# A change to a kernel

A Trainium2 kernel in Tile for eight cores. Each change is traced through the code before it is run; then its result is given, and at the end why.

## The inputs

From the reference program:

~~~python
kernel_name = 'mk_adj_preln_d2_adj_r2_510ff8'
~~~

The reference program's inputs, by name, type and shape, before any split over the cores:

~~~text
x: bfloat16 [4096, 128]
adj: bfloat16 [4096, 4096]
L0_gnn_t: bfloat16 [1]
L0_gnn_alpha: bfloat16 [1]
L0_gnn_W: bfloat16 [128, 128]
L0_gnn_b: bfloat16 [128]
L1_gnn_W1: bfloat16 [128, 128]
L1_gnn_b1: bfloat16 [128]
L1_gnn_W2: bfloat16 [128, 128]
L1_gnn_b2: bfloat16 [128]
~~~

## The kernel

This version passes the check below.

~~~python
from concourse import mybir, bass
from concourse.masks import make_identity
AF = mybir.ActivationFunctionType
ALU = mybir.AluOpType
AX = mybir.AxisListType
BF = mybir.dt.bfloat16
F32 = mybir.dt.float32
F16 = mybir.dt.float16
U32 = mybir.dt.uint32
I32 = mybir.dt.int32
GROUPS = [list(range(8))]
OFF = 2.0 ** -10
AG = "R p f -> S p R f"
def input_shard_spec():
    rows = (("core_a", "core_b", "hbm"), None)
    return {"adj": rows, "x": rows}
ENG = mybir.EngineType
def kernel(tc, ins, outs):
    nc = tc.nc
    with tc.sbuf_pool(name="sb", bufs=1) as sb, tc.psum_pool(name="ps", bufs=1) as ps:
        with tc.manual_schedule(engines={ENG.PE, ENG.DVE, ENG.Activation, ENG.Pool, ENG.SP}):
            body(tc, nc, sb, ps, ins, outs)
def body(tc, nc, sb, ps, ins, outs):
    A, x, out = ins["adj"][:, :], ins["x"][:, :], outs[0][:, :]
    hd = nc.dram_tensor("uw_table", [4096, 128], BF)
    drow = nc.dram_tensor("d_row", [512], F32)
    krow = nc.dram_tensor("k_row", [3, 512], F32)
    nc.scalar.preload_act_table_set("natural_log_exp_and_others")
    def big(dt=F32, n=512):
        return ps.tile([128, n], dt, name="bank", bufs=8)
    def sm(shape, dt=F32):
        return ps.tile(shape, dt, name="bank", bufs=8)
    def T(name, shape, dt=F32, **kw):
        return sb.tile(shape, dt, name=name, **kw)
    xs = T("xs", [128, 4, 128], BF)
    an = [T(f"an{t}", [128, 4096], BF, tag=f"an{t}") for t in range(4)]
    Av = A.rearrange("(p t) c -> p t c", t=4)
    wl = T("wl", [128, 3, 128], BF)
    al = T("al", [128, 1], BF)
    b1r = T("b1r", [1, 128], BF)
    bb = T("bb", [128, 2, 128], BF)
    nc.sync.dma_start(out=xs[:], in_=x.rearrange("(p t) c -> p t c", t=4))
    nc.scalar.dma_start(out=wl[:, 0, :], in_=ins["L0_gnn_W"][:, :])
    nc.scalar.dma_start(out=al[:], in_=ins["L0_gnn_alpha"][:].partition_broadcast(128))
    def load(t, h):
        nc.sync.dma_start(out=an[t][:, h * 2048:(h + 1) * 2048], in_=Av[:, t, h * 2048:(h + 1) * 2048])
    load(0, 0)
    load(0, 1)
    load(1, 0)
    identb = T("identb", [128, 128], BF)
    make_identity(nc, identb[:])
    identh = T("identh", [128, 128], F16)
    make_identity(nc, identh[:])
    warm = T("warm", [128, 512], BF)
    nc.vector.memset(warm[:], 0.0)
    def heat(n):
        pwm = big(F32, 512)
        for i in range(n):
            nc.tensor.matmul(pwm[:], lhsT=warm[:, 0:128], rhs=warm[:], start=True, stop=True)
    heat(8)
    eps5 = T("eps5", [128, 1])
    nc.vector.memset(eps5[:], 1e-5)
    eps10 = T("eps10", [128, 1])
    nc.vector.memset(eps10[:], 1e-10)
    noff = T("noff", [128, 1])
    nc.vector.memset(noff[:], -OFF)
    nhalf = T("nhalf", [128, 2])
    nc.vector.memset(nhalf[:], -0.5)
    ones = T("ones", [128, 128])
    nc.vector.memset(ones[:], 1.0)
    onesh = T("onesh", [128, 256], F16)
    nc.vector.memset(onesh[:], 1.0)
    pk = [T(f"pk{b}", [128, 4096]) for b in range(2)]
    def index_half(b, h):
        nc.gpsimd.iota(pk[b][:, h * 2048:(h + 1) * 2048].bitcast(I32), pattern=[[512, 8], [1, 2], [4, 128]], base=2 * h, channel_multiplier=0)
    icki = T("icki", [128, 32], I32)
    nc.gpsimd.iota(icki[:], pattern=[[1, 4], [512, 8]], base=0, channel_multiplier=0)
    ipki = T("ipki", [128, 128], I32)
    nc.gpsimd.iota(ipki[:], pattern=[[4, 128]], base=0, channel_multiplier=0)
    ngi = T("ngi", [2, 1], I32)
    nc.gpsimd.iota(ngi[:], pattern=[[1, 1]], base=0, channel_multiplier=-1)
    ick = T("ick", [128, 32])
    nc.gpsimd.tensor_copy(ick[:], icki[:])
    ipk = T("ipk", [128, 128], F16)
    nc.gpsimd.tensor_copy(ipk[:], ipki[:])
    p4i = T("p4i", [128, 1], I32)
    nc.gpsimd.iota(p4i[:], pattern=[[0, 1]], base=0, channel_multiplier=4)
    p4, np4 = T("p4", [128, 1]), T("np4", [128, 1])
    nc.gpsimd.tensor_copy(p4[:], p4i[:])
    nc.gpsimd.tensor_scalar(np4[:], p4[:], -1.0, None, ALU.mult)
    ng = T("ng", [2, 1])
    nc.gpsimd.tensor_copy(ng[:], ngi[:])
    index_half(0, 0)
    junk2 = T("junk2", [128, 2048], BF)
    augall = [T(f"augall{h}", [128, 8, 256], F16) for h in range(2)]
    st = T("st0", [128, 4, 6])
    mv = T("mv0", [128, 4, 2])
    rstd = T("rstd0", [128, 4])
    hc = T("hc", [128, 4, 128])
    h1 = T("h1", [128, 4, 128], F16)
    pw0 = sm([128, 128], BF)
    nc.tensor.transpose(pw0[:], wl[:, 0, :], identb[:])
    wt = T("wt", [128, 128], BF)
    for t in range(4):
        nc.vector.bn_stats(st[:, t, :], xs[:, t, :])
    for t in range(4):
        nc.vector.bn_aggr(mv[:, t, :], st[:, t, :])
    nc.scalar.activation(rstd[:], mv[:, :, 1], AF.Ln, bias=eps5[:, 0:1])
    nc.scalar.activation(rstd[:], rstd[:], AF.Exp, scale=-0.5)
    nc.scalar.copy(wt[:], pw0[:])
    for t in range(4):
        nc.vector.tensor_scalar(hc[:, t, :], xs[:, t, :], mv[:, t, 0:1], 0.0, ALU.subtract, ALU.max)
    for t in range(4):
        if t < 3:
            nc.vector.tensor_scalar(h1[:, t, :], hc[:, t, :], rstd[:, t:t + 1], None, ALU.mult)
        else:
            nc.scalar.activation(h1[:, t, :], hc[:, t, :], AF.Copy, scale=rstd[:, t:t + 1])
    af = T("af", [128, 1])
    oma = T("oma", [128, 1])
    at = [T(f"at{c}", [128, 8, 512], BF) for c in range(4)]
    def transposes(t, h):
        a4 = an[t][:, h * 2048:(h + 1) * 2048].rearrange("p (r q s) -> p r s q", q=128, s=4)
        pts = []
        for part in range(2):
            pt = big(BF, 1024)
            for c in range(8):
                nc.tensor.transpose(pt[:, c * 128:(c + 1) * 128], a4[:, part * 2 + c // 4, c % 4, :], identb[:])
            pts.append(pt[:].rearrange("p (c i) -> p c i", i=128))
        return pts
    def evac(eng, t, h, pv, part):
        dst = at[h * 2 + part][:, :, t * 128:(t + 1) * 128]
        src = pv[part]
        if eng == "A":
            nc.scalar.copy(dst, src)
        else:
            nc.vector.tensor_copy(dst, src)
    def both(t, h, e0="A", e1="V"):
        pv = transposes(t, h)
        evac(e0, t, h, pv, 0)
        evac(e1, t, h, pv, 1)
    pht = sm([128, 512], F16)
    pg = sm([128, 512])
    hT = T("hT", [128, 512], F16)
    ga = [T(f"ga{e}", [128, 256], F16) for e in range(2)]
    gb = T("gb", [128, 512], F16)
    gall = T("gall", [128, 2, 8, 256], F16)
    rs2h = T("rs2h", [128, 4, 2])
    junk = T("junk", [128, 2048], BF)
    def rowsum(t, h):
        nc.vector.tensor_scalar(junk[:], an[t][:, h * 2048:(h + 1) * 2048], 1.0, None, ALU.mult, ALU.add, accum_out=rs2h[:, t, h:h + 1])
    def rowsum_act(t, h):
        nc.scalar.activation(junk2[:], an[t][:, h * 2048:(h + 1) * 2048], AF.Copy, accum_out=rs2h[:, t, h:h + 1])
    with tc.collective(replica_groups=GROUPS, shared_outs=[gall[:, 0], gall[:, 1]], sems=2) as cc:
        def gpart(e):
            for t in (2 * e, 2 * e + 1):
                nc.tensor.matmul(pg[:, t * 128:(t + 1) * 128], lhsT=hT[:, t * 128:(t + 1) * 128], rhs=wt[:], start=True, stop=True)
            c = slice(e * 256, e * 256 + 256)
            nc.vector.tensor_scalar(ga[e][:], pg[:, c], af[:, 0:1], None, ALU.mult)
            n = cc.remote_dma_broadcast_einops(gall[:, e], ga[e][:], remote_sem=cc.sems[e], repeat=AG)
            cc.wait_inc(cc.sems[e], n, acquire=[gall[:, e]])
        for t in range(2):
            nc.tensor.transpose(pht[:, t * 128:(t + 1) * 128], h1[:, t, :], identh[:])
        nc.vector.tensor_copy(hT[:, 0:256], pht[:, 0:256])
        for t in range(2, 4):
            nc.tensor.transpose(pht[:, t * 128:(t + 1) * 128], h1[:, t, :], identh[:])
        nc.scalar.copy(hT[:, 256:512], pht[:, 256:512])
        nc.vector.tensor_copy(af[:], al[:])
        nc.vector.tensor_scalar(oma[:], af[:], -1.0, 1.0, ALU.mult, ALU.add)
        gpart(0)
        nc.vector.tensor_copy(an[1][0:1, 2048:2050], ga[0][0:1, 0:2])
        load(1, 1)
        gpart(1)
        nc.vector.tensor_copy(an[2][0:1, 0:2], ga[1][0:1, 0:2])
    load(2, 0)
    load(2, 1)
    nc.sync.dma_start(out=bb[:, 0, :], in_=ins["L0_gnn_b"][:].partition_broadcast(128))
    load(3, 0)
    load(3, 1)
    nc.sync.dma_start(out=b1r[:], in_=ins["L1_gnn_b1"][:].unsqueeze(0))
    nc.sync.dma_start(out=wl[:, 1, :], in_=ins["L1_gnn_W1"][:, :])
    nc.sync.dma_start(out=wl[:, 2, :], in_=ins["L1_gnn_W2"][:, :])
    nc.sync.dma_start(out=bb[:, 1, :], in_=ins["L1_gnn_b2"][:].partition_broadcast(128))
    index_half(1, 0)
    index_half(0, 1)
    index_half(1, 1)
    for h in range(2):
        nc.gpsimd.memset(augall[h][:], 0.0)
    nc.scalar.activation(gb[:], pg[:], AF.Copy, scale=oma[:, 0:1])
    rowsum(0, 0)
    both(0, 0)
    both(0, 1)
    rowsum(0, 1)
    both(1, 0)
    rs = T("rs", [128, 4])
    dv = T("dv", [128, 4])
    lnr = T("lnr", [128, 4])
    inv = T("inv", [128, 4])
    x1 = T("x1", [128, 4, 128])
    u = [T(f"u{t}", [128, 128], BF) for t in range(4)]
    uall = [T(f"uall{t}", [128, 8, 128], BF) for t in range(4)]
    py = [None] * 4
    rstd1 = [T(f"rs1{t}", [128, 1]) for t in range(4)]
    c1 = [T(f"c1{t}", [128, 128]) for t in range(4)]
    def degrees(a, b):
        deg, eq = T(f"deg{a}", [128, b - a]), T(f"eq{a}", [128, b - a])
        nc.vector.tensor_tensor(rs[:, a:b], rs2h[:, a:b, 0], rs2h[:, a:b, 1], ALU.add)
        nc.scalar.activation(lnr[:, a:b], rs[:, a:b], AF.Ln)
        nc.scalar.activation(dv[:, a:b], lnr[:, a:b], AF.Exp, scale=-0.5)
        nc.vector.tensor_scalar(deg[:], rs[:, a:b], af[:, 0:1], oma[:, 0:1], ALU.mult, ALU.add)
        nc.vector.tensor_scalar(eq[:], deg[:], 0.0, None, ALU.is_equal)
        nc.vector.tensor_tensor(deg[:], deg[:], eq[:], ALU.add)
        nc.vector.reciprocal(deg[:], deg[:])
        nc.vector.tensor_tensor(inv[:, a:b], deg[:], eq[:], ALU.subtract)
    def product1(t, e):
        if e == 0:
            py[t] = sm([128, 128])
            nc.tensor.matmul(py[t][:], lhsT=identh[:], rhs=gb[:, t * 128:(t + 1) * 128], start=True, stop=False)
        for r in range(8):
            for o in range(2):
                nc.tensor.matmul(py[t][:], lhsT=at[r // 2][:, r % 2 * 4 + e * 2 + o, t * 128:(t + 1) * 128], rhs=gall[:, e, r, o * 128:(o + 1) * 128], start=False, stop=e == 1 and r == 7 and o == 1)
    def norm_a(t):
        tmp, mv, st = T(f"tmp{t}", [128, 128]), T(f"mv1{t}", [128, 2]), T(f"st1{t}", [128, 6])
        nc.vector.scalar_tensor_tensor(tmp[:], py[t][:], inv[:, t:t + 1], bb[:, 0, :], ALU.mult, ALU.add)
        nc.vector.scalar_tensor_tensor(x1[:, t, :], tmp[:], 0.0, xs[:, t, :], ALU.max, ALU.add)
        nc.vector.bn_stats(st[:], x1[:, t, :])
        nc.vector.bn_aggr(mv[:], st[:])
        nc.scalar.activation(rstd1[t][:], mv[:, 1:2], AF.Ln, bias=eps5[:, 0:1])
        nc.scalar.activation(rstd1[t][:], rstd1[t][:], AF.Exp, scale=-0.5)
        nc.vector.tensor_scalar(c1[t][:], x1[:, t, :], mv[:, 0:1], 0.0, ALU.subtract, ALU.max)
    def norm_b(t):
        nc.vector.tensor_scalar(u[t][:], c1[t][:], rstd1[t][:, 0:1], dv[:, t:t + 1], ALU.mult, ALU.mult)
    z = [T(f"z{h}", [128, 256], F16) for h in range(2)]
    nsq = T("nsq", [128, 4])
    aug = [T(f"aug{h}", [2, 256], F16) for h in range(2)]
    zall = [T(f"zall{h}", [128, 8, 256], F16) for h in range(2)]
    hv = hd[:, :].rearrange("(r p s) f -> p r (s f)", r=8, s=4)
    outs1 = [v[:] for v in uall + zall + augall] + [hv]
    x1b = T("x1b", [128, 4, 128])
    hl = T("hl", [128, 4])
    S = T("S", [128, 4, 4])
    ssum, lns, d2v = T("ssum", [128, 4]), T("lns", [128, 4]), T("d2v", [128, 4])
    g = T("g", [128, 16, 128], BF)
    m16 = [T(f"m16{t}", [128, 16]) for t in range(4)]
    m8 = T("m8", [128, 4, 8])
    idx = T("idx", [128, 4, 4], U32)
    d2 = T("d2", [128, 4, 4])
    mh = m8[:].rearrange("p t n -> p (t n)").bitcast(F16).rearrange("p (t n two) -> p t n two", t=4, two=2)
    ki = T("ki", [128, 4, 2, 4], U32)
    kf = T("kf", [128, 4, 2, 4])
    on = T("on", [128, 4, 128], F16)
    kbc = [T(f"kbc{t}", [128, 512]) for t in range(3)]
    oc = T("oc", [128, 16, 32])
    q = [T(f"q{t}", [128, 1]) for t in range(4)]
    qu = [T(f"qu{s}", [128, 128], BF) for s in range(4)]
    qp = [T(f"qp{s}", [128, 8, 1]) for s in range(4)]
    q16 = T("q16", [128, 32], F16)
    fin = [T(f"fin{h}", [128, 256], BF) for h in range(2)]
    def unit(h, t, wa=None, wb=None):
        fill(h, t, wa, wb)
        pick(h, t)
    def pick(h, t):
        nc.vector.max(m16[t][:, h * 8:(h + 1) * 8], pk[t % 2][:, h * 2048:(h + 1) * 2048])
    def fill(h, t, wa=None, wb=None):
        zf = zall[h][:].rearrange("p r i -> p (r i)")
        gf = augall[h][:].rearrange("p r i -> p (r i)")
        b = t % 2
        kv = pk[b][:].bitcast(F16).rearrange("p (n two) -> p n two", two=2)
        zown = z[t // 2][:, (t % 2) * 128:(t % 2 + 1) * 128]
        for m in range(2):
            pd = [big(), big()]
            for e in range(2):
                c = (2 * m + e) * 512
                nc.tensor.matmul(pd[e][:], lhsT=zown, rhs=zf[:, c:c + 512], start=True, stop=False)
            for e in range(2):
                c, w0 = (2 * m + e) * 512, 64 * e
                nc.tensor.matmul(pd[e][:], lhsT=onesh[w0:w0 + 64, 0:128], rhs=gf[w0:w0 + 64, c:c + 512], start=False, stop=True, tile_position=(w0, 0))
            for e in range(2):
                o = h * 2048 + (2 * m + e) * 512
                nc.scalar.activation(kv[:, o:o + 512, 1], pd[e][:], AF.Identity, bias=nsq[:, t:t + 1], scale=2.0)
            for f in (wa, wb)[m] or ():
                weight_step(*f)
    def top4(t):
        nc.vector.max(m8[:, t, :], m16[t][:])
    def index(t):
        low = m8[:, t, 0:4].bitcast(U32)
        nc.vector.tensor_single_scalar(idx[:, t, :], low, 0xFFFF, ALU.bitwise_and)
        nc.vector.tensor_single_scalar(ki[:, t, 0, :], low, 0x1FC, ALU.bitwise_and)
        nc.vector.tensor_single_scalar(ki[:, t, 1, :], low, 0xE03, ALU.bitwise_and)
    def weight_step(t, i):
        v = d2[:, t, :]
        if i == 0:
            nc.scalar.activation(v, mh[:, t, 0:4, 1], AF.Relu, bias=noff[:, 0:1], scale=-1.0)
        elif i == 1:
            nc.scalar.activation(v, v, AF.Ln, bias=eps10[:, 0:1])
        elif i == 2:
            nc.scalar.activation(v, v, AF.Exp, scale=0.5)
        elif i == 3:
            nc.scalar.activation(S[:, t, :], v, AF.Exp, scale=-0.5, accum_out=ssum[:, t:t + 1])
        elif i == 4:
            nc.scalar.activation(lns[:, t:t + 1], ssum[:, t:t + 1], AF.Ln, bias=rs[:, t:t + 1])
        else:
            nc.scalar.activation(q[t][:], lns[:, t:t + 1], AF.Exp, bias=hl[:, t:t + 1], scale=-0.5)
    def float_index(t):
        nc.vector.tensor_copy(kf[:, t], ki[:, t])
        if t < 3:
            nc.sync.dma_start(out=krow[t].rearrange("(k p) -> p k", p=128), in_=kf[:, t, 0, :])
            nc.sync.dma_start(out=kbc[t][:], in_=krow[t].partition_broadcast(128))
    def gather(t, k):
        nc.gpsimd.indirect_dma_start(out=g[:, t * 4 + k, :], out_offset=None, in_=hd[:, :], in_offset=bass.IndirectOffsetOnAxis(ap=idx[:, t, k:k + 1], axis=0))
    def partition_hot(t):
        o = oh[:, t * 4:(t + 1) * 4, :].rearrange("p k i -> p (k i)")
        if t < 2:
            nc.scalar.activation(kbc[t][:], kbc[t][:], AF.Square, bias=np4[:, 0:1])
            nc.scalar.activation(o, kbc[t][:], AF.Relu, bias=ones[:, 0:1], scale=-1.0)
        else:
            nc.vector.tensor_scalar(o, kbc[t][:], p4[:, 0:1], None, ALU.is_equal)
    def chunk_hot():
        k4 = [128, 4, 4, 32]
        o = oc[:].rearrange("p (t k) c -> p t k c", t=4)
        nc.vector.tensor_tensor(o, ick[:].unsqueeze(1).unsqueeze(1).to_broadcast(k4), kf[:, :, 1, :].unsqueeze(3).to_broadcast(k4), ALU.is_equal)
        nc.vector.tensor_tensor(o, o, S[:].unsqueeze(3).to_broadcast(k4), ALU.mult)
    def hots(t):
        for k in range(4):
            nc.vector.tensor_scalar(on[:, k, :], ipk[:], kf[:, t, 0, k:k + 1], None, ALU.is_equal)
    def turn(t):
        po = big(F16, 512)
        for k in range(4):
            nc.tensor.transpose(po[:, k * 128:(k + 1) * 128], on[:, k, :], identh[:])
        nc.scalar.copy(oh[:, t * 4:(t + 1) * 4, :], po[:].rearrange("p (k i) -> p k i", i=128))
    dbc = T("dbc", [128, 512])
    with tc.collective(replica_groups=GROUPS, shared_outs=outs1, sems=9) as cc:
        def send(dst, src, k):
            n = cc.remote_dma_broadcast_einops(dst, src, remote_sem=cc.sems[k], repeat=AG)
            cc.wait_inc(cc.sems[k], n, acquire=[dst])
        product1(0, 0)
        both(1, 1)
        product1(0, 1)
        rowsum_act(2, 0)
        rowsum(1, 0)
        rowsum(1, 1)
        degrees(0, 2)
        both(2, 0)
        rowsum_act(2, 1)
        norm_a(0)
        both(2, 1)
        norm_b(0)
        send(uall[0][:], u[0][:], 0)
        product1(1, 0)
        product1(1, 1)
        norm_a(1)
        both(3, 0)
        norm_b(1)
        send(uall[1][:], u[1][:], 1)
        both(3, 1, "A", "A")
        rowsum(3, 0)
        rowsum(3, 1)
        degrees(2, 4)
        nc.sync.dma_start(out=drow[:].rearrange("(t p) -> p t", p=128), in_=dv[:])
        nc.sync.dma_start(out=dbc[:], in_=drow[:].partition_broadcast(128))
        product1(2, 0)
        product1(2, 1)
        norm_a(2)
        norm_b(2)
        send(uall[2][:], u[2][:], 2)
        product1(3, 0)
        product1(3, 1)
        norm_a(3)
        norm_b(3)
        send(uall[3][:], u[3][:], 3)
        pz = [big(F32, 256) for h in range(2)]
        def pass2(s, h, r0=0, r1=8):
            for r in range(r0, r1):
                nc.tensor.matmul(pz[h][:], lhsT=uall[s][:, r, :], rhs=at[r // 2][:, r % 2 * 4 + s, h * 256:(h + 1) * 256], start=s == 0 and r == 0, stop=s == 3 and r == 7)
        pass2(0, 0)
        pass2(1, 0)
        pass2(0, 1)
        pass2(2, 0)
        put = sm([128, 512], BF)
        for t in range(4):
            nc.tensor.transpose(put[:, t * 128:(t + 1) * 128], u[t][:], identb[:])
        uT = T("uT", [128, 512], BF)
        nc.vector.tensor_copy(uT[:], put[:])
        pass2(1, 1)
        puw = sm([128, 512])
        for t in range(4):
            nc.tensor.matmul(puw[:, t * 128:(t + 1) * 128], lhsT=uT[:, t * 128:(t + 1) * 128], rhs=wl[:, 2, :], start=True, stop=True)
        uw = T("uw", [128, 512], BF)
        nc.scalar.copy(uw[:], puw[:])
        pz1, zsq, pq2 = [None] * 2, [None] * 2, [None] * 2
        def zbias(h):
            pz1[h] = sm([128, 256])
            nc.tensor.matmul(pz1[h][:], lhsT=b1r[:], rhs=onesh[0:1, :], start=True, stop=False)
        def za(h):
            z0 = T(f"z0{h}", [128, 256], F16)
            nc.vector.tensor_tensor(z0[:], pz[h][:], dbc[:, h * 256:(h + 1) * 256], ALU.mult)
            return z0
        def zw(h, z0):
            nc.tensor.matmul(pz1[h][:], lhsT=wl[:, 1, :], rhs=z0[:], start=False, stop=True)
        def zb(h):
            zt = T(f"zt{h}", [128, 256])
            nc.scalar.mul(zt[:], pz1[h][:], 0.1)
            nc.vector.tensor_tensor(z[h][:], pz1[h][:], zt[:], ALU.max)
            zsq[h] = T(f"zsq{h}", [128, 256])
            nc.scalar.activation(zsq[h][:], z[h][:], AF.Square)
            send(zall[h][:], z[h][:], 4 + h)
        def zn(h):
            pq2[h] = sm([128, 512])
            nc.tensor.matmul(pq2[h][0:2, 0:256], lhsT=nhalf[:], rhs=zsq[h][:], start=True, stop=True)
        def zc(h):
            H = T(f"H{h}", [2, 256], F16)
            nc.vector.tensor_copy(H[:], pq2[h][0:2, 0:256])
            nc.vector.scalar_tensor_tensor(aug[h][:], H[:], ng[:, 0:1], pq2[h][0:2, 0:256], ALU.mult, ALU.add)
        def zd(h):
            n = 0
            for b in (0, 64):
                n += cc.remote_dma_broadcast_einops(augall[h][b:b + 2, :, :], aug[h][:], remote_sem=cc.sems[6 + h], repeat=AG)
            cc.wait_inc(cc.sems[6 + h], n, acquire=[augall[h][0:2, :, :], augall[h][64:66, :, :]])
        def ze(h):
            psq = big(F32, 2)
            for t in range(2):
                nc.tensor.matmul(psq[:, t:t + 1], lhsT=zsq[h][:, t * 128:(t + 1) * 128], rhs=ones[:, 0:1], start=True, stop=True)
            nc.vector.tensor_scalar(nsq[:, 2 * h:2 * h + 2], psq[:], -1.0, -OFF, ALU.mult, ALU.add)
        zbias(0)
        pass2(3, 0)
        z00 = za(0)
        pass2(2, 1, 0, 4)
        zw(0, z00)
        pass2(2, 1, 4, 8)
        pass2(3, 1)
        zb(0)
        zn(0)
        zc(0)
        zd(0)
        ze(0)
        heat(4)
        z01 = za(1)
        zbias(1)
        zw(1, z01)
        heat(2)
        zb(1)
        fill(0, 0)
        zn(1)
        zc(1)
        zd(1)
        ze(1)
        pick(0, 0)
        n = cc.remote_dma_broadcast_einops(hv, uw[:], remote_sem=cc.sems[8], repeat=AG)
        cc.wait_inc(cc.sems[8], n, acquire=[hv])
    nc.gpsimd.tensor_tensor(x1b[:], x1[:], bb[:, 1, :].unsqueeze(1).to_broadcast([128, 4, 128]), ALU.add)
    nc.vector.tensor_scalar(hl[:], lnr[:], 0.5, None, ALU.mult)
    oh = T("oh", [128, 16, 128], F16, tag="an2")
    Gt = T("Gt", [128, 4, 8, 128], BF, tag="gall")
    fall = T("fall", [128, 2, 8, 256], BF, tag="an1")
    wd = T("wd", [128, 16, 128], BF, tag="an0")
    with tc.collective(replica_groups=GROUPS, shared_outs=[Gt[:, s] for s in range(4)] + [v[:] for v in qp] + [fall[:, h] for h in range(2)], sems=10) as cc:
        def send(dst, src, k):
            n = cc.remote_dma_broadcast_einops(dst, src, remote_sem=cc.sems[k], repeat=AG)
            cc.wait_inc(cc.sems[k], n, acquire=[dst])
        def send_q(t):
            send(qp[t][:], q[t][:], 4 + t)
            send(Gt[:, t], qu[t][:], t)
        def scale_u(t):
            nc.vector.tensor_scalar(qu[t][:], uw[:, t * 128:(t + 1) * 128], q[t][:, 0:1], None, ALU.mult)
        def gathers(t):
            for k in range(4):
                gather(t, k)
        acc = [sm([128, 256]) for h in range(2)]
        zero = warm[0:1, 0:128]
        unit(0, 1)
        unit(1, 0)
        top4(0)
        index(0)
        gathers(0)
        unit(1, 1)
        top4(1)
        float_index(0)
        index(1)
        unit(0, 2, [(0, 0), (0, 1)], [(0, 2), (0, 3)])
        float_index(1)
        gather(1, 0)
        gather(1, 1)
        unit(1, 2, [(0, 4), (0, 5), (1, 0)], [(1, 1), (1, 2)])
        top4(2)
        scale_u(0)
        send_q(0)
        gather(1, 2)
        gather(1, 3)
        index(2)
        gather(2, 0)
        gather(2, 1)
        unit(0, 3, [(1, 3), (1, 4)], [(1, 5)])
        scale_u(1)
        float_index(2)
        send_q(1)
        gather(2, 2)
        gather(2, 3)
        fill(1, 3, [(2, 0), (2, 1)], [(2, 2), (2, 3), (2, 4), (2, 5)])
        nc.scalar.activation(qu[2][:], uw[:, 256:384], AF.Copy, scale=q[2][:, 0:1])
        send_q(2)
        partition_hot(0)
        pick(1, 3)
        top4(3)
        index(3)
        float_index(3)
        for i in range(6):
            weight_step(3, i)
        gather(3, 0)
        gather(3, 1)
        hots(3)
        scale_u(3)
        send_q(3)
        gather(3, 2)
        gather(3, 3)
        chunk_hot()
        def dense(s, h):
            for t in (2 * h, 2 * h + 1):
                for r in range(8):
                    nc.tensor.matmul(acc[h][:, (t % 2) * 128:(t % 2 + 1) * 128], lhsT=at[r // 2][:, r % 2 * 4 + s, t * 128:(t + 1) * 128], rhs=Gt[:, s, r, :], start=False, stop=False)
        for h in range(2):
            nc.tensor.matmul(acc[h][:], lhsT=zero, rhs=warm[0:1, 0:256], start=True, stop=False)
        dense(0, 0)
        dense(0, 1)
        dense(1, 0)
        dense(1, 1)
        dense(2, 0)
        dense(2, 1)
        turn(3)
        partition_hot(1)
        for t in range(4):
            nc.scalar.activation(d2v[:, t:t + 1], lns[:, t:t + 1], AF.Exp, scale=-0.5)
        partition_hot(2)
        for s in range(4):
            nc.vector.tensor_copy(q16[:, s * 8:(s + 1) * 8], qp[s][:, :, 0])
        wq, w = T("wq", [128, 16, 32]), T("w", [128, 16])
        half = [slice(0, 8), slice(8, 16)]
        pq = [None] * 2
        for h in range(2):
            pq[h] = big(F32, 256)
            for k in range(8):
                nc.tensor.matmul(pq[h][:, k * 32:(k + 1) * 32], lhsT=oh[:, h * 8 + k, :], rhs=q16[:], start=True, stop=True)
            nc.vector.tensor_tensor(wq[:, half[h], :], pq[h][:].rearrange("p (k c) -> p k c", c=32), oc[:, half[h], :], ALU.mult)
        for h in range(2):
            nc.vector.tensor_reduce(w[:, half[h]], wq[:, half[h], :], AX.X, ALU.add)
        for k in range(16):
            if k % 8 < 5:
                nc.vector.tensor_scalar(wd[:, k, :], identb[:], w[:, k:k + 1], None, ALU.mult)
            else:
                nc.scalar.activation(wd[:, k, :], identb[:], AF.Copy, scale=w[:, k:k + 1])
        ov = out.rearrange("(r p h t) f -> h p r (t f)", r=8, h=2, t=2)
        dense(3, 0)
        dense(3, 1)
        for h in range(2):
            for k in range(h * 8, h * 8 + 8):
                t = k // 4
                nc.tensor.matmul(acc[h][:, (t % 2) * 128:(t % 2 + 1) * 128], lhsT=wd[:, k, :], rhs=g[:, k, :], start=False, stop=False)
            nc.tensor.matmul(acc[h][:], lhsT=zero, rhs=warm[0:1, 0:256], start=False, stop=True)
            for t in (2 * h, 2 * h + 1):
                o = (t % 2) * 128
                nc.vector.scalar_tensor_tensor(fin[h][:, o:o + 128], acc[h][:, o:o + 128], d2v[:, t:t + 1], x1b[:, t, :], ALU.mult, ALU.add)
            send(fall[:, h], fin[h][:], 8 + h)
            nc.sync.dma_start(out=ov[h], in_=fall[:, h])
~~~

## The check

Each version is built for the chip and then run in the instruction-level simulator with its race detector on. The run must end, and the outputs must be finite and agree with the reference within bounds. A version can fail by a data race, a semaphore race, a deadlock, NaN or inf, wrong values, a read of memory that it has not written, or a refusal by the build. The simulator fills memory that was never written with NaN and refuses most reads of bytes that still belong to an earlier tile. Tile gives a tile its slot at its first write; tiles of one tag take their slots in the order in which the code first writes them, while other ready work may be reordered; a deadlock over slots is found when the kernel is built.

## Change 1, to the kernel above

~~~diff
--- before.py
+++ after.py
@@ -1,3 +1,4 @@
+from contextlib import ExitStack
 from concourse import mybir, bass
 from concourse.masks import make_identity
 AF = mybir.ActivationFunctionType
@@ -17,19 +18,24 @@
 ENG = mybir.EngineType
 def kernel(tc, ins, outs):
     nc = tc.nc
-    with tc.sbuf_pool(name="sb", bufs=1) as sb, tc.psum_pool(name="ps", bufs=1) as ps:
+    with tc.sbuf_pool(name="sb", bufs=1) as sb:
         with tc.manual_schedule(engines={ENG.PE, ENG.DVE, ENG.Activation, ENG.Pool, ENG.SP}):
-            body(tc, nc, sb, ps, ins, outs)
-def body(tc, nc, sb, ps, ins, outs):
+            with ExitStack() as stack:
+                body(tc, nc, sb, stack, ins, outs)
+def body(tc, nc, sb, stack, ins, outs):
     A, x, out = ins["adj"][:, :], ins["x"][:, :], outs[0][:, :]
     hd = nc.dram_tensor("uw_table", [4096, 128], BF)
     drow = nc.dram_tensor("d_row", [512], F32)
     krow = nc.dram_tensor("k_row", [3, 512], F32)
     nc.scalar.preload_act_table_set("natural_log_exp_and_others")
+    ps = stack.enter_context(tc.psum_pool(name="ps", bufs=1))
+    banks = 8
     def big(dt=F32, n=512):
-        return ps.tile([128, n], dt, name="bank", bufs=8)
+        return ps.tile([128, n], dt, name="bank", bufs=banks)
     def sm(shape, dt=F32):
-        return ps.tile(shape, dt, name="bank", bufs=8)
+        return ps.tile(shape, dt, name="bank", bufs=banks)
+    def wide():
+        return ps.tile([128, 1024], F32, name="wide", bufs=3)
     def T(name, shape, dt=F32, **kw):
         return sb.tile(shape, dt, name=name, **kw)
     xs = T("xs", [128, 4, 128], BF)
@@ -207,10 +213,9 @@
         nc.scalar.activation(lnr[:, a:b], rs[:, a:b], AF.Ln)
         nc.scalar.activation(dv[:, a:b], lnr[:, a:b], AF.Exp, scale=-0.5)
         nc.vector.tensor_scalar(deg[:], rs[:, a:b], af[:, 0:1], oma[:, 0:1], ALU.mult, ALU.add)
-        nc.vector.tensor_scalar(eq[:], deg[:], 0.0, None, ALU.is_equal)
-        nc.vector.tensor_tensor(deg[:], deg[:], eq[:], ALU.add)
-        nc.vector.reciprocal(deg[:], deg[:])
-        nc.vector.tensor_tensor(inv[:, a:b], deg[:], eq[:], ALU.subtract)
+        nc.vector.scalar_tensor_tensor(eq[:], deg[:], 0.0, deg[:], ALU.is_equal, ALU.add)
+        nc.vector.reciprocal(eq[:], eq[:])
+        nc.vector.scalar_tensor_tensor(inv[:, a:b], deg[:], 0.0, eq[:], ALU.not_equal, ALU.mult)
     def product1(t, e):
         if e == 0:
             py[t] = sm([128, 128])
@@ -260,23 +265,25 @@
         pick(h, t)
     def pick(h, t):
         nc.vector.max(m16[t][:, h * 8:(h + 1) * 8], pk[t % 2][:, h * 2048:(h + 1) * 2048])
+    def mains(h, t, m):
+        zf = zall[h][:].rearrange("p r i -> p (r i)")
+        zown = z[t // 2][:, (t % 2) * 128:(t % 2 + 1) * 128]
+        pd = wide()
+        for e in range(2):
+            c = (2 * m + e) * 512
+            nc.tensor.matmul(pd[:, e * 512:(e + 1) * 512], lhsT=zown, rhs=zf[:, c:c + 512], start=True, stop=False)
+        return pd
+    def augs(h, t, m, pd):
+        gf = augall[h][:].rearrange("p r i -> p (r i)")
+        kv = pk[t % 2][:].bitcast(F16).rearrange("p (n two) -> p n two", two=2)
+        for e in range(2):
+            c, w0 = (2 * m + e) * 512, 64 * e
+            nc.tensor.matmul(pd[:, e * 512:(e + 1) * 512], lhsT=onesh[w0:w0 + 64, 0:128], rhs=gf[w0:w0 + 64, c:c + 512], start=False, stop=True, tile_position=(w0, 0))
+        o = h * 2048 + m * 1024
+        nc.scalar.activation(kv[:, o:o + 1024, 1], pd[:], AF.Identity, bias=nsq[:, t:t + 1], scale=2.0)
     def fill(h, t, wa=None, wb=None):
-        zf = zall[h][:].rearrange("p r i -> p (r i)")
-        gf = augall[h][:].rearrange("p r i -> p (r i)")
-        b = t % 2
-        kv = pk[b][:].bitcast(F16).rearrange("p (n two) -> p n two", two=2)
-        zown = z[t // 2][:, (t % 2) * 128:(t % 2 + 1) * 128]
         for m in range(2):
-            pd = [big(), big()]
-            for e in range(2):
-                c = (2 * m + e) * 512
-                nc.tensor.matmul(pd[e][:], lhsT=zown, rhs=zf[:, c:c + 512], start=True, stop=False)
-            for e in range(2):
-                c, w0 = (2 * m + e) * 512, 64 * e
-                nc.tensor.matmul(pd[e][:], lhsT=onesh[w0:w0 + 64, 0:128], rhs=gf[w0:w0 + 64, c:c + 512], start=False, stop=True, tile_position=(w0, 0))
-            for e in range(2):
-                o = h * 2048 + (2 * m + e) * 512
-                nc.scalar.activation(kv[:, o:o + 512, 1], pd[e][:], AF.Identity, bias=nsq[:, t:t + 1], scale=2.0)
+            augs(h, t, m, mains(h, t, m))
             for f in (wa, wb)[m] or ():
                 weight_step(*f)
     def top4(t):
@@ -347,21 +354,22 @@
         send(uall[0][:], u[0][:], 0)
         product1(1, 0)
         product1(1, 1)
+        degrees(2, 3)
+        both(3, 0)
         norm_a(1)
-        both(3, 0)
         norm_b(1)
         send(uall[1][:], u[1][:], 1)
-        both(3, 1, "A", "A")
-        rowsum(3, 0)
+        both(3, 1)
+        rowsum_act(3, 0)
         rowsum(3, 1)
-        degrees(2, 4)
-        nc.sync.dma_start(out=drow[:].rearrange("(t p) -> p t", p=128), in_=dv[:])
-        nc.sync.dma_start(out=dbc[:], in_=drow[:].partition_broadcast(128))
         product1(2, 0)
         product1(2, 1)
         norm_a(2)
         norm_b(2)
         send(uall[2][:], u[2][:], 2)
+        degrees(3, 4)
+        nc.sync.dma_start(out=drow[:].rearrange("(t p) -> p t", p=128), in_=dv[:])
+        nc.sync.dma_start(out=dbc[:], in_=drow[:].partition_broadcast(128))
         product1(3, 0)
         product1(3, 1)
         norm_a(3)
@@ -415,11 +423,13 @@
             for b in (0, 64):
                 n += cc.remote_dma_broadcast_einops(augall[h][b:b + 2, :, :], aug[h][:], remote_sem=cc.sems[6 + h], repeat=AG)
             cc.wait_inc(cc.sems[6 + h], n, acquire=[augall[h][0:2, :, :], augall[h][64:66, :, :]])
+        psq = [None] * 2
         def ze(h):
-            psq = big(F32, 2)
+            psq[h] = big(F32, 2)
             for t in range(2):
-                nc.tensor.matmul(psq[:, t:t + 1], lhsT=zsq[h][:, t * 128:(t + 1) * 128], rhs=ones[:, 0:1], start=True, stop=True)
-            nc.vector.tensor_scalar(nsq[:, 2 * h:2 * h + 2], psq[:], -1.0, -OFF, ALU.mult, ALU.add)
+                nc.tensor.matmul(psq[h][:, t:t + 1], lhsT=zsq[h][:, t * 128:(t + 1) * 128], rhs=ones[:, 0:1], start=True, stop=True)
+        def zf(h):
+            nc.vector.tensor_scalar(nsq[:, 2 * h:2 * h + 2], psq[h][:], -1.0, -OFF, ALU.mult, ALU.add)
         zbias(0)
         pass2(3, 0)
         z00 = za(0)
@@ -427,22 +437,28 @@
         zw(0, z00)
         pass2(2, 1, 4, 8)
         pass2(3, 1)
+        zbias(1)
         zb(0)
+        z01 = za(1)
         zn(0)
+        zw(1, z01)
+        ze(0)
         zc(0)
         zd(0)
-        ze(0)
-        heat(4)
-        z01 = za(1)
-        zbias(1)
-        zw(1, z01)
-        heat(2)
+        zf(0)
+        heat(1)
         zb(1)
-        fill(0, 0)
+        stack.close()
+        ps = stack.enter_context(tc.psum_pool(name="ps2", bufs=1))
+        banks = 2
+        pd = mains(0, 0, 0)
         zn(1)
+        augs(0, 0, 0, pd)
+        ze(1)
+        augs(0, 0, 1, mains(0, 0, 1))
         zc(1)
         zd(1)
-        ze(1)
+        zf(1)
         pick(0, 0)
         n = cc.remote_dma_broadcast_einops(hv, uw[:], remote_sem=cc.sems[8], repeat=AG)
         cc.wait_inc(cc.sems[8], n, acquire=[hv])
~~~

### Trace

1. The diff, hunk by hunk.
 - Import and `kernel`: the PSUM pool moves out of `kernel` into `body`, under an `ExitStack`.
 - Head of `body`: `ps` is entered on `stack`; `banks = 8` replaces the literal 8 in `big` and `sm`; new tag `wide`, [128, 1024] F32, 3 bufs.
 - `degrees`: four vector operations become three; touches `deg`, `eq`, `inv`.
 - `fill`: split into `mains` and `augs`; two one-bank tiles become one two-bank tile, and two activations become one of 1024 columns.
 - Layer 1 order: `degrees(2, 4)` becomes (2, 3) and (3, 4); `both(3, 0)` moves before `norm_a(1)`; `both(3, 1)` uses ACT and DVE; `rowsum(3, 0)` becomes `rowsum_act(3, 0)`; the `drow`/`dbc` DMAs move after `send(uall[2])`.
 - `ze` is split into `ze` and `zf`, with `psq` a list.
 - z section: reordered; `stack.close()`, new pool `ps2`, `banks = 2`.

2. Python names. `big`, `sm` and `wide` are nested in `body`, and `ps` and `banks` are rebound in `body` itself, so the closures see the new values at each call. `def zf(h)` sits in `body`; `mains` assigns its own local `zf = zall[h]...`, so nothing collides. An `ExitStack` can be entered again after `close()`. Names resolve.

3. `degrees`. `eq = (deg == 0) + deg`: for deg = 0 it gives 1, for deg = 5 it gives 5. The reciprocal gives 1 and 0.2. `inv = (deg != 0) * eq` gives 0 and 0.2. The old code gave 1 - 1 = 0 and 0.2 - 0. Same values. All operands are SBUF at partition 0, so no quadrant mismatch arises. Tile names are `deg0`, `deg2`, `deg3`, all distinct.

4. Are the row sums ready for the split calls? `degrees(2, 3)` reads `rs2h[:, 2:3, 0]` and `[.., 1]`, written by `rowsum_act(2, 0)` and `rowsum_act(2, 1)`, both earlier in the code. `degrees(3, 4)` reads t = 3, written by `rowsum_act(3, 0)` and `rowsum(3, 1)`, also earlier. `norm_a(2)` needs `inv[:, 2:3]` and `norm_b(2)` needs `dv[:, 2:3]`: both come from (2, 3). `norm_a(3)` comes after (3, 4). The DMA of `dv[:]` to `drow` follows all four columns, and `dbc` is first read in `za(0)`. Order holds.

5. The first pool around the z section, tag `bank`, 8 slots. First writes from `pz` on: pz[0], pz[1], put, puw, pz1[0], pz1[1], pq2[0], psq[0], then `pwm` of `heat(1)`. The ninth is `pwm`. `put` and `puw` are finished by `uT` and `uw`, and pz[0] by `za(0)`, all ahead of it. No cycle there.

6. Is any tile of the closed pool used after `stack.close()`? `pz[1]` is last read in `za(1)`, `pz1[1]` in `zb(1)`, `pq2[0]` in `zc(0)`, `psq[0]` in `zf(0)`; all stand before the close. `zn(1)` and `ze(1)` make fresh tiles after it. `pg`, `pht` and `py` finish earlier. Clean. How the builder hands banks from `ps` to `ps2` is not printed; the tile layer orders accesses to slots.

7. Space in `ps2`: `wide` is 1024 x 4 = 4096 bytes, two banks, times 3 = 6 banks; `bank` is 2 x 1 = 2 banks. Total 8 banks of 2 KiB, exactly the PSUM size. It fits.

8. `mains`/`augs` operands. Each matmul writes 512 fp32 columns: e = 0 hits bytes 0 to 2047, e = 1 bytes 2048 to 4095, one bank each. The "PSUM — Partial Sum Buffer" page of the Trainium skill limits one matmul output to one bank, and that is kept. `start=True` clears only the bank it writes, so the two groups do not disturb each other. The `augs` row tiles at 0 and 64 write different banks. The activation reads both banks; the skill's "Advanced Engine Details and Errata" page says trn2 allows reading multiple PSUM banks with one instruction. Output for h = 0, m = 1: columns 1024 to 2047, the same places as before.

9. Does early `augs(0, 0, 0, pd)` have its inputs? `nsq[:, 0:1]` comes from `zf(0)`, `augall[0]` from `zd(0)`, `zall[0]` from `zb(0)`, all earlier. `zf(1)` writes nsq columns 2 and 3, first used by t = 2. Satisfied.

10. Slots of tag `bank` with `banks = 2`, by first write. `zn(1)`: pq2[1] takes slot 0. `ze(1)`: psq[1] takes slot 1. `zc(1)` and `zf(1)` read them last, so both come free. All `fill` calls afterwards use `wide`.

11. The last section. `acc = [sm([128, 256]) for h in range(2)]` makes two tiles of tag `bank`; their first writes are `nc.tensor.matmul(acc[h][:], lhsT=zero, ..., start=True, stop=False)` for h = 0 and 1. They take slots 0 and 1. How long do they live? acc[0] is last read by the `scalar_tensor_tensor` into `fin[0]`, acc[1] by that into `fin[1]`, both in the final loop.

12. Between them is `turn(3)`: `po = big(F16, 512)`, tag `bank`, `bufs=banks` = 2. Its first write is `nc.tensor.transpose(po[:, k * 128:...], on[:, k, :], identb/identh)`, with `identh` in the code, after the first writes of both acc tiles. It needs a third slot, and only two exist. Could it take a slot before acc? Tiles of one tag are first written in code order, so no.

13. Can acc be released first? Its final reads follow the matmuls with `lhsT=wd[:, k, :]`. `wd` needs `w`, `w` needs `wq`, `wq` needs `pq[h]`, and `pq[h]` reads `oh[:, h * 8 + k, :]`. For h = 1, k = 4 to 7, that is `oh[:, 12:16]`, written by `nc.scalar.copy(oh[:, t * 4:...], po[:]...)` in `turn(3)`. So po waits for an acc slot, and acc waits for po. `pq[0]` and `pq[1]` are also `big` tiles and close the same loop again. Under the old code 8 slots had room for acc[0], acc[1], po, pq[0] and pq[1], five tiles.

14. Could `banks` be raised again, or another pool be open? The last hunk ends at `cc.wait_inc(cc.sems[8], ...)`; no later line assigns `banks` or `ps`. The cycle stands.

15. Weighing. The arithmetic, the operands and the reordered producers hold, and PSUM fits exactly. The slot cycle on tag `bank` in `ps2` is certain on every schedule, and it is met when the kernel is built, ahead of any simulated race. Forecast: a deadlock over slots, with `po` of `turn(3)` waiting on `acc`.

Verdict before the run: it deadlocks (chance of passing: 3 in 100).

### Result

The version deadlocked.

~~~text
concourse.bass_interp.DeadlockException: Deadlock detected!
Tile bank_1182 (needed by I-1183, InstMatmult from kernel.py::335) is waiting for a slot of tag 'bank' (without tag= or offset=, a tile's tag is its name) of pool 'ps2' (bufs=2); all of that tag's slots are held by bank_865, bank_866.
If the tiles on a line above must be live at the same time, raise bufs= for their tag or give some of them another tag.
Core 0, ins I-1184, InstMatmult from kernel.py::335 deadlocked waiting for instruction I-1183, InstMatmult from kernel.py::335 to start in instruction I-1184
Core 0, ins I-1185, InstMatmult from kernel.py::335 deadlocked waiting for instruction I-1183, InstMatmult from kernel.py::335 to start in instruction I-1185
Core 0, ins I-1187, InstTensorCopy from kernel.py::336 deadlocked waiting for instruction I-1186, InstMatmult from kernel.py::335 to complete in instruction I-1187
Core 0, ins I-1187, InstTensorCopy from kernel.py::336 deadlocked waiting for instruction I-1183, InstMatmult from kernel.py::335 to complete in instruction I-1187
Core 0, ins I-1187, InstTensorCopy from kernel.py::336 deadlocked waiting for instruction I-1184, InstMatmult 
~~~

## Trying a fix

Steps 12 and 13 found it: bank_865 and bank_866 are the two `acc` tiles, bank_1182 is `po`, and I-1183 is the first of four transposes in `turn(3)`. `pq` would stall next. All three temporaries fit the `wide` slots, which are idle after `fill(1, 3)`.

~~~diff
--- before.py
+++ after.py
@@ -35,6 +35,6 @@
     def sm(shape, dt=F32):
         return ps.tile(shape, dt, name="bank", bufs=banks)
-    def wide():
-        return ps.tile([128, 1024], F32, name="wide", bufs=3)
+    def wide(dt=F32, n=1024):
+        return ps.tile([128, n], dt, name="wide", bufs=3)
     def T(name, shape, dt=F32, **kw):
         return sb.tile(shape, dt, name=name, **kw)
@@ -331,5 +331,5 @@
             nc.vector.tensor_scalar(on[:, k, :], ipk[:], kf[:, t, 0, k:k + 1], None, ALU.is_equal)
     def turn(t):
-        po = big(F16, 512)
+        po = wide(F16, 512)
         for k in range(4):
             nc.tensor.transpose(po[:, k * 128:(k + 1) * 128], on[:, k, :], identh[:])
@@ -552,5 +552,5 @@
         pq = [None] * 2
         for h in range(2):
-            pq[h] = big(F32, 256)
+            pq[h] = wide(F32, 256)
             for k in range(8):
                 nc.tensor.matmul(pq[h][:, k * 32:(k + 1) * 32], lhsT=oh[:, h * 8 + k, :], rhs=q16[:], start=True, stop=True)
~~~

`acc` keeps both `bank` slots, while `po`, `pq[0]` and `pq[1]` need at most three `wide` slots, each freed by an earlier activation that needs none of them. The space total stays at 6 + 2 = 8 banks, and the smaller tiles fit a two-bank slot. What remains is a fault the deadlock hid, most likely around the pool swap or the two-bank reads; none is visible in the code. Chance of passing: 86 in 100.

The patched version passed the check.

The pass confirms that the slot deadlock is gone and that the two-bank fills and the pool swap pass the check; the patched version was not run on a chip. The patch cures the fault for the check and keeps the whole change. Each temporary now occupies two banks while live. Placing both `acc` tiles in one `wide` tile would be another place to mend, not run. The moves of `po` and of `pq` were not tested apart.

## Why change 1 failed

Tiles of one tag that must be live together need that many slots; the rule comes from the code and the message. Before the change the eight `bank` slots protected these same lines. After it, `acc[0]`, `acc[1]` and `po` must be live together on two slots. `acc[0]` is held because its last matmuls need `pq[0]`, a tile of the same tag that gets its slot after `po`; those of `acc[1]` need `pq[1]`, which also comes after `po` and reads what `turn(3)` writes.

On a chip. The build stops while the instructions are being ordered, so no program exists and nothing reaches a chip.

The trace in hindsight. The forecast was right. Steps 11 to 13 decided it, and step 14 rightly found no later line that raises `banks`. Step 13 concludes too broadly from its `oh` link, which holds for `acc[1]` only: the closing matmuls of `acc[0]` need `oh[:, 0:8]`, which `turn(3)` does not write. One thing that ties `acc[0]` in is `pq[0]`, which the step mentions only as a second loop. The verdict is unaffected.

The failing run settles that the build stops at the slot wait of `turn(3)`. It does not test the values of the new `degrees`, the two-bank activation or the moved DMAs; the patched version keeps those lines, so its pass covers them in the simulator. Step 6 left open how banks pass from `ps` to `ps2`, since no printed line shows it; the patched version keeps this handover, which closes the question for the check only.

To carry over. When a change lowers the slot count of a shared PSUM tag partway through a kernel, follow every later tile of that tag to the end, including helpers outside the diff, and count how many must be live while a long-lived accumulator holds its slots.
